# A change to a kernel

A Trainium2 kernel in raw Bass. Each change is traced through the code before it is run; then its result is given, and at the end why.

## The reference

~~~python
import numpy as np
import jax
import jax.numpy as jnp
def _softmax(x, axis=-1):
    return jax.nn.softmax(x, axis=axis)
def _gelu(x):
    return jax.nn.gelu(x, approximate=True)
def _silu(x):
    return jax.nn.silu(x)
def _sigmoid(x):
    return jax.nn.sigmoid(x)
def _layernorm(x, axis=-1, eps=1e-05):
    m = jnp.mean(x, axis=axis, keepdims=True)
    v = jnp.var(x, axis=axis, keepdims=True)
    return (x - m) / jnp.sqrt(v + eps)
def _scatter_add(tgt, idx, src, axis=0):
    return tgt.at[idx].add(src)
def _segment_sum(src, seg, n):
    return jax.ops.segment_sum(src, seg, n)
kernel_name = 'mk_gnn_ffn_d1_gnn_r8_6e35b1'
def setup_inputs(seed: int=0):
    np.random.seed(seed)
    _w = jnp.asarray
    def _rec_inputs():
        import jax
        import jax.numpy as jnp
        _gk = jax.random.key(seed)
        x = -0.0003019 + 1 * jax.random.normal(jax.random.fold_in(_gk, 1), (1250, 1024), jnp.float32)
        src = jax.random.randint(jax.random.fold_in(_gk, 2), (20000,), 0, 1250, jnp.int32)
        dst = jnp.minimum((1250 * jax.random.uniform(jax.random.fold_in(_gk, 3), (20000,)) ** 2.0).astype(jnp.int32), 9999)
        _o = jnp.argsort(dst, stable=True)
        src = src[_o]
        dst = dst[_o]
        return (x, src, dst)
    x, src, dst = _rec_inputs()
    def _L0_gnn_setup():
        import jax, jax.numpy as jnp
        import numpy as np
        N = 2500
        E = 40000
        D_IN = 1024
        D_OUT = 1024
        key = jax.random.key(seed)
        k1, k2, k3, k4 = jax.random.split(key, 4)
        x = jax.random.normal(k1, (N, D_IN), dtype=jnp.float32)
        edge_index = jax.random.randint(k2, (2, E), 0, N, dtype=jnp.int64)
        W = jax.random.normal(k3, (D_OUT, D_IN), dtype=jnp.float32) * (1.0 / np.sqrt(D_IN))
        b = jax.random.normal(k4, (D_OUT,), dtype=jnp.float32) * 0.01
        return {'x': x, 'edge_index': edge_index, 'W': W, 'b': b}
    _L0_gnn_all = _L0_gnn_setup()
    _L0_gnn_in = {k: v for k, v in _L0_gnn_all.items() if k in ('W', 'b')}
    del _L0_gnn_all
    def _L0_ffn_setup():
        import jax, jax.numpy as jnp
        import numpy as np
        EPS = 1e-05
        def _quantize(W):
            gamma = jnp.mean(jnp.abs(W))
            return jnp.clip(jnp.round(W / (gamma + EPS)), -1.0, 1.0)
        key = jax.random.key(seed)
        k_x, k_w1, k_b1, k_w2, k_b2 = jax.random.split(key, 5)
        n_embd = 1024
        d_ff = 4 * n_embd
        B, S = (4, 512)
        bound1 = 1.0 / np.sqrt(n_embd)
        bound2 = 1.0 / np.sqrt(d_ff)
        x = jax.random.normal(k_x, (B, S, n_embd), dtype=jnp.float32)
        W1 = jax.random.uniform(k_w1, (d_ff, n_embd), jnp.float32, -bound1, bound1)
        b1 = jax.random.uniform(k_b1, (d_ff,), jnp.float32, -bound1, bound1)
        W2 = jax.random.uniform(k_w2, (n_embd, d_ff), jnp.float32, -bound2, bound2)
        b2 = jax.random.uniform(k_b2, (n_embd,), jnp.float32, -bound2, bound2)
        return {'x': x, 'W1': W1, 'b1': b1, 'W2': W2, 'b2': b2}
    _L0_ffn_all = _L0_ffn_setup()
    _L0_ffn_in = {k: v for k, v in _L0_ffn_all.items() if k in ('W1', 'b1', 'W2', 'b2')}
    del _L0_ffn_all
    return {'x': x, 'src': src, 'dst': dst, 'L0_gnn_W': _L0_gnn_in['W'], 'L0_gnn_b': _L0_gnn_in['b'], 'L0_ffn_W1': _L0_ffn_in['W1'], 'L0_ffn_b1': _L0_ffn_in['b1'], 'L0_ffn_W2': _L0_ffn_in['W2'], 'L0_ffn_b2': _L0_ffn_in['b2']}
def reference(x, src, dst, L0_gnn_W, L0_gnn_b, L0_ffn_W1, L0_ffn_b1, L0_ffn_W2, L0_ffn_b2):
    import jax
    import jax.numpy as jnp
    def _L0_gnn_ref(x, edge_index, W, b):
        import jax, jax.numpy as jnp
        import numpy as np
        N = 2500
        E = 40000
        D_IN = 1024
        D_OUT = 1024
        num_nodes = x.shape[0]
        self_idx = jnp.arange(num_nodes, dtype=edge_index.dtype)
        ei = jnp.concatenate([edge_index, jnp.stack([self_idx, self_idx], axis=0)], axis=1)
        row, col = (ei[0], ei[1])
        h = jnp.einsum('nd,od->no', x, W) + b
        deg = jnp.zeros((num_nodes,), dtype=h.dtype).at[row].add(1.0)
        deg_inv_sqrt = deg ** (-0.5)
        norm = deg_inv_sqrt[row] * deg_inv_sqrt[col]
        msg = norm[:, None] * h[col]
        out = jax.ops.segment_sum(msg, row, num_segments=num_nodes)
        return out
    def _L0_ffn_ref(x, W1, b1, W2, b2):
        import jax, jax.numpy as jnp
        import numpy as np
        EPS = 1e-05
        def _quantize(W):
            gamma = jnp.mean(jnp.abs(W))
            return jnp.clip(jnp.round(W / (gamma + EPS)), -1.0, 1.0)
        Wq1 = _quantize(W1)
        Wq2 = _quantize(W2)
        h = jax.nn.relu(jnp.einsum('bsd,fd->bsf', x, Wq1) + b1)
        out = jnp.einsum('bsf,df->bsd', h, Wq2) + b2
        return out
    edge_index = jnp.stack([src, dst])
    x = x + _L0_gnn_ref(_layernorm(x, axis=-1), edge_index, L0_gnn_W, L0_gnn_b)
    x = x + _L0_ffn_ref(_layernorm(x, axis=-1)[None], L0_ffn_W1, L0_ffn_b1, L0_ffn_W2, L0_ffn_b2)[0]
    return x
_drawn_inputs = setup_inputs
def setup_inputs(seed=0):
    import zlib
    import numpy as np
    out = dict(_drawn_inputs(seed))
    spreads = {}
    factors = {'L0_gnn_b': 7.337, 'L0_ffn_b1': 64.0, 'L0_ffn_b2': 64.0}
    for name, (base, spread) in spreads.items():
        noise = np.random.default_rng([zlib.crc32(name.encode()), seed]).standard_normal(out[name].shape)
        drawn = base * np.exp(spread * noise) if base else spread * noise
        out[name] = jnp.asarray(drawn.astype(out[name].dtype))
    for name, factor in factors.items():
        out[name] = (out[name] * factor).astype(out[name].dtype)
    return out
~~~

## The kernel

This version passes the check below. Parts that the changes do not touch are left out, as marked.

~~~python
from contextlib import ExitStack
import concourse.bass as bass
from concourse import mybir
F32 = mybir.dt.float32
F16 = mybir.dt.float16
BF16 = mybir.dt.bfloat16
F8 = mybir.dt.float8e4
I32 = mybir.dt.int32
ALU = mybir.AluOpType
ACT = mybir.ActivationFunctionType
AX = mybir.AxisListType
P = 128
NODES = 1250
EDGES = 20000
D = 1024
F = 4096
TILE = 125
NT = NODES // TILE
ET = EDGES // TILE
GROUP = 4
EG = ET // GROUP
KD = D // P
KF = F // P
HALF = D // 2
EPS = 1e-5
LNS = float(2 ** 10)
TOP = float(2 ** 14)
EXACT16 = 2048
DIGIT = 256.0
DIGIT_MAX = 127
EXPONENT = 0x7F800000
ROUND = 12582912.0
THIRD = 417
THIRDS = 3
COLS = THIRD * THIRDS
SLOT_S, SLOT_D = THIRD + 1, TILE + 1
SLOTS = 4 * GROUP
MAX_STEPS = EG // 2
FIELD_BITS = 7
FIELD = 2 ** FIELD_BITS
SHIFT = NT * MAX_STEPS + 2 * NT
BLOCKS = ((0, 500), (500, 500), (1000, 250))
WCH = D
NCH = D * F // (P * WCH)
WG_LOADS = 4
WG_K = KD // WG_LOADS
WG_BEFORE = 3
RAW = 3
DEG_TILES = 16
DEG_CHUNKS = ET // DEG_TILES
DEG_RING = 6
A_WG = 2 * KD * NODES
A_SIZE = A_WG + 2 * KD * D
A_SRC = 4 * KD * TILE
A_DST = A_SRC + (SLOTS + 1) * SLOT_S
A_DIGITS = A_DST + SLOTS * SLOT_D + SLOTS % 2
B_H = 0
B_C = 2 * NT * D
B_CLO = B_C + NT * COLS
B_IOTA = B_CLO + NT * COLS // 2 + 1
B_IDX = B_IOTA + THIRD + 1
B_IOTA_DST = B_IDX + 2 * 4 * (ET + NT)
B_REST = B_IOTA_DST + TILE * GROUP
B_W2 = 0
B_HID = KF * D // 2
B_SIZE = B_HID + KF * 2 * BLOCKS[0][1]
TURN_BANK, H_BANK, C_BANK, SUM_BANK = 0, 2, 4, 7
AGG_BANKS = (4, 2)
UP_BANKS = (6, 7, 2, 3)
DOWN_BANKS = (4, 0)
def gnn_ffn(nc, x, src_t, dst_t, dst_g, wg_t, bg, w1_t, b1, w2_t, b2, out):
    ctx = ExitStack()
    with ctx:
        def sb(name, shape, dt):
            return ctx.enter_context(nc.sbuf_tensor(name, shape, dt))
        def sem(name):
            return ctx.enter_context(nc.semaphore(name))
        area_a = sb("area_a", [P, A_SIZE], F16)
        area_b = sb("area_b", [P, B_SIZE], F16)
        xt = sb("xt", [P, 2, D], F32)
        xn = sb("xn", [P, 2, D], F32)
        ev = sb("ev", [P, 2, D], F32)
# ... lines 83 to 86 left out
        pcol = sb("pcol", [P, 1], F32)
        b1s = sb("b1s", [P, KF], F32)
        small = sb("small", [P, 96], F32)
        small_i = sb("small_i", [P, NT + 2], I32)
        ps = ctx.enter_context(nc.psum_tensor("ps", [P, 8, 512], F32))
        x1b = nc.dram_tensor("x1b", (NODES, D), F32).ap()
        ln_t = area_a[:, 0:A_WG].rearrange("p (s k n) -> p s k n", s=2, k=KD)
        ln_r = area_a[:, 0:A_SRC].rearrange("p (u s k n) -> p u s k n", u=2, s=2, k=KD)
        wg = area_a[:, A_WG:A_SIZE].rearrange("p (s k n) -> p s k n", s=2, k=KD)
        wg_junk = area_a[:, A_WG:A_SIZE].bitcast(BF16)
# ... lines 97 to 108 left out
        iota = area_b[:, B_IOTA:B_IOTA + THIRD]
        idx = area_b[:, B_IDX:B_IOTA_DST].bitcast(F32).rearrange("p (a c) -> p a c", a=4)
        src_col, src_third, src_value = idx[:, 0, :], idx[:, 1, :], idx[:, 2, :]
        dst_16 = idx[:, 3, 0:ET // 2].bitcast(F16)
        dst_rel = idx[:, 3, ET // 2:ET].bitcast(F16)
        iota_dst = area_b[:, B_IOTA_DST:B_REST].rearrange("p (n g) -> p n g", g=GROUP)
        hot_size = DEG_TILES * TILE
        hot_lo = area_b[:, B_C:B_C + DEG_RING * hot_size].rearrange("p (r n c) -> p r n c", r=DEG_RING, c=DEG_TILES)
        b_rep = B_C + DEG_RING * hot_size
        iota_rep = area_b[:, b_rep:b_rep + hot_size].rearrange("p (n c) -> p n c", c=DEG_TILES)
        hot_hi = area_b[:, b_rep + hot_size:b_rep + hot_size + ET * NT].rearrange("p (c n) -> p c n", c=ET)
        src_lo = area_b[:, b_rep + hot_size + ET * NT:b_rep + hot_size + ET * NT + ET]
        ident16 = area_b[:, B_REST:B_REST + P]
        wabs = area_b[:, B_REST + P:B_REST + P + 4 * NCH].bitcast(F32).rearrange(
            "p (w m) -> p w m", w=2)
        b_run = B_REST + P + 4 * NCH
        run = area_b[:, b_run:b_run + 8 * (NT + 1)].bitcast(F32).rearrange("p (a s t) -> p a s t", a=2, s=2)
        tile_start = area_b[:, b_run + 8 * (NT + 1):b_run + 8 * (NT + 1) + 2 * NT].bitcast(F32)
        idx_i = ev[:, 0, 0:2 * ET].bitcast(I32)
        idx_g = ev[:, 0, 2 * ET:2 * ET + EDGES // EG].bitcast(I32)
        src_hi = ev[:, 1, 0:ET]
        src_f = ev[:, 1, ET:2 * ET + NT]
        w2q = area_b[:, B_W2:B_HID].bitcast(F8).rearrange("p (f n) -> p f n", f=KF)
        hid = area_b[:, B_HID:B_SIZE].rearrange("p (f s n) -> p f s n", f=KF, s=2)
        entry = sb("entry", [P, NT + 1], F32)
        def col(a, n=1):
            return small[:, a:a + n]
# ... lines 136 to 138 left out
        deg, dinv = col(62, NT), col(72, NT)
        h_scale, out_scale = rel_a, rel_b
        peak, peak_all = col(82), col(83)
        deg_max = col(1)
# ... lines 143 to 163 left out
        consts_done, table_done = sem("consts_done"), sem("table_done")
        squares_done, squares_in, squares_sum = sem("squares_done"), sem("squares_in"), sem("squares_sum")
        sumsq_done, root_done, scales_done = sem("sumsq_done"), sem("root_done"), sem("scales_done")
        eps_set = sem("eps_set")
        wg_hi_done, wg_done = sem("wg_hi_done"), sem("wg_done")
        hot_done, hot_used = sem("hot_done"), sem("hot_used")
        deg_done, deg_root, peak_in, peak_done, degrees_done = (
            sem("deg_done"), sem("deg_root"), sem("peak_in"), sem("peak_done"), sem("degrees_done"))
# ... lines 172 to 190 left out
        def load_tile(eng, t):
            entry = eng.value_load(small_i[0:1, t:t + 1], min_val=0, max_val=FIELD ** 2 * 4 * FIELD - 1)
            return (eng.snap(entry >> 2 * FIELD_BITS, min_val=0, max_val=4 * FIELD - 1),
                    [eng.snap((entry >> FIELD_BITS) & FIELD - 1, min_val=0, max_val=FIELD - 1),
                     eng.snap(entry & FIELD - 1, min_val=0, max_val=FIELD - 1)])
        def bases(eng, base, before, end):
            return [base, eng.snap(base + end[0] * 2 - before[1] * 2, min_val=0, max_val=8 * FIELD)]
        def load_peak(eng):
            return eng.value_load(small_i[0:1, NT + 1:NT + 2], min_val=0, max_val=EDGES + 1)
        def edge_tile(base, step, half):
            return nc.s_assert_within((base + step * 2 + (half - SHIFT)) * GROUP, 0, ET - GROUP,
                                      skip_runtime_bounds_check_because="first + 2 steps <= EG by the table")
        def passes_before(before, end, r):
            return before * (THIRDS - 1 - r) + end * r
        def norm(k, s):
            if k < NT:
                return ln_r[:, k % 2, s, :, :]
            return ln_t[:, s, :, (k - NT) * TILE:(k - NT + 1) * TILE]
        def relu_tile(u, number):
            return xn[:, u // 2, (u % 2) * HALF:(u % 2) * HALF + number].unsqueeze(1)
        SUMS = [7] * 6 + [6] * 3 + [4]
        QUANTS = [3] * 8 + [2, 1]
        EARLY = sum(QUANTS)
# ... lines 214 to 226 left out
        def chunk_src(n):
            w, m = n // NCH, n % NCH
            if w:
                return w2_t[m * P:(m + 1) * P, :]
            q, k = m // KD, m % KD
            return w1_t[k * P:(k + 1) * P, q * WCH:(q + 1) * WCH]
        def wait_chunk(eng, kind, n):
            at = place[kind, n]
            eng.wait_ge(raw_in[slot_of[at]], 16 * slot_use[at])
            return stages[slot_of[at]]
        def quantised(n):
            w, m = n // NCH, n % NCH
            if w:
                return w2q[:, m, :]
            q, k = m // KD, m % KD
            return w1q[:, k, q * WCH:(q + 1) * WCH]
        def BESIDE(f):
            return min(EARLY + 1 + -(-f * (2 * NCH - EARLY) // KF), 2 * NCH)
        block = ctx.enter_context(nc.Block())
        def store_out(sp, i):
            sp.wait_ge(out_done, i + 3)
            sp.dma_start(out[i * TILE:(i + 1) * TILE, :], ev[0:TILE, i % 2, :]).then_inc(stored[i % 2], 16)
        @block.sync
        def _(sp):
            sent = [0]
            def load_chunk():
                n = sent[0]
                if slot_last[n] is not None:
                    kind, last = order[slot_last[n]]
                    sp.wait_ge(w_summed if kind == "sum" else w_quant, last + 1)
                elif slot_of[n] > RAW:
                    sp.wait_ge(x1b_stored[slot_of[n] - RAW - 1], 16 * NT // 2)
                sp.dma_start(stages[slot_of[n]], chunk_src(order[n][1])).then_inc(raw_in[slot_of[n]], 16)
                sent[0] += 1
            def load_x(k):
                t = k % NT
                if 2 <= k < NT + 2:
                    sp.wait_ge(xn_done, k - 1)
                elif k >= NT + 2:
                    sp.wait_ge(x1_done, k - NT - 1)
                sp.dma_start(xt[0:TILE, k % 2, :], x[t * TILE:(t + 1) * TILE, :]).then_inc(x_in[k % 2], 16)
            sp.dma_start(idx_i[0:TILE, 0:ET], src_t).then_inc(edges_in, 16)
            sp.dma_start(idx_i[0:TILE, ET:2 * ET], dst_t).then_inc(edges_in, 16)
            sp.dma_start(idx_g[0:EG, :], dst_g).then_inc(edges_in, 16)
            for s in range(WG_LOADS):
                if s == 2:
                    load_x(0)
                sp.dma_start(wg_raw[:, s * WG_K:(s + 1) * WG_K, :],
                             wg_t[s * WG_K * P:(s + 1) * WG_K * P, :].rearrange("(k p) n -> p k n", p=P)
                             ).then_inc(wg_in[s], 16)
            sp.dma_start(brow[:, :], bg.partition_broadcast(P)).then_inc(bg_in, 16)
            sp.dma_start(b1s[:, :], b1).then_inc(b1_in, 16)
            load_x(1)
            for t in range(NT):
                if t + 2 < NT:
                    load_x(t + 2)
                if t == NT - 1:
                    load_x(NT)
                    load_x(NT + 1)
                for _ in range(SUMS[t]):
                    load_chunk()
            sp.wait_ge(h_out, NT)
            sp.dma_start(brow[:, :], b2.partition_broadcast(P)).then_inc(b2_in, 16)
            for i in range(NT):
                if 1 <= i < NT - 1:
# ... lines 292 to 308 left out
            for s in range(2):
                sp.wait_ge(stored[s], 16 * NT // 2)
        @block.gpsimd
        def _(pool):
            nc.gpsimd.iota(tile_start[:, :], pattern=[[TILE, NT]], base=0, channel_multiplier=0,
                           allow_small_or_imprecise_dtypes=True).then_inc(pcol_done, 1)
            nc.gpsimd.iota(pcol[:, :], pattern=[[1, 1]], base=0, channel_multiplier=1,
                           allow_small_or_imprecise_dtypes=True).then_inc(pcol_done, 1)
            nc.gpsimd.iota(iota[:, :], pattern=[[1, THIRD]], base=0, channel_multiplier=0,
                           allow_small_or_imprecise_dtypes=True).then_inc(iota_done, 1)
            nc.gpsimd.iota(iota_dst[:, :, :], pattern=[[1, TILE], [0, GROUP]], base=0, channel_multiplier=0,
                           allow_small_or_imprecise_dtypes=True)
            nc.gpsimd.iota(iota_rep[:, :, :], pattern=[[1, TILE], [0, DEG_TILES]], base=0, channel_multiplier=0,
                           allow_small_or_imprecise_dtypes=True).then_inc(iota_done, 1)
            pool.wait_ge(votes_in, 1)
            nc.gpsimd.partition_all_reduce(voted, votes, P, bass.bass_isa.ReduceOp.max).then_inc(votes_done, 1)
            pool.wait_ge(peak_in, 1)
            nc.gpsimd.partition_all_reduce(peak_all, peak, P, bass.bass_isa.ReduceOp.max).then_inc(peak_done, 1)
            for k in range(KD):
                pool.wait_ge(wg_hi_done, k + 1)
                nc.gpsimd.tensor_tensor(wg[:, 1, k, :], wg_raw[:, k, :], wg[:, 0, k, :],
                                        ALU.subtract).then_inc(wg_done, 1)
            def ln_low(k):
                pool.wait_ge(turned_hi, k + 1)
                nc.gpsimd.tensor_tensor(
                    norm(k, 1), xn[:, k % 2, 0:KD * TILE].rearrange("p (b n) -> p b n", b=KD),
                    norm(k, 0), ALU.subtract).then_inc(ln_done, 1)
            def h_parts(t):
                pool.wait_ge(h_scaled, t + 1)
                nc.gpsimd.tensor_copy(h[0:TILE, 0, t, :], ev[0:TILE, t % 2, :]).then_inc(h_hi, 1)
                pool.wait_ge(h_hi, t + 1)
                nc.gpsimd.tensor_tensor(h[0:TILE, 1, t, :], ev[0:TILE, t % 2, :], h[0:TILE, 0, t, :],
                                        ALU.subtract).then_inc(h_ready, 1)
            ln_low(0)
            pool.wait_ge(degrees_done, 1)
            largest = load_peak(pool)
            for t in range(NT):
                if t >= 1:
                    h_parts(t - 1)
                with pool.If(largest <= DIGIT_MAX):
                    pool.wait_ge(c_split, t + 1)
                    nc.gpsimd.tensor_tensor(digits[0:TILE, t % 2, 1, :], digits[0:TILE, t % 2, 1, :],
                                            ct[0:TILE, t, THIRD:2 * THIRD], ALU.subtract).then_inc(c_low, 1)
                if t + 1 < NT:
                    ln_low(t + 1)
            h_parts(NT - 1)
            pool.wait_ge(b2_in, 16)
            for i in range(NT):
                if i == NT - 1:
# ... lines 358 to 361 left out
                pool.wait_ge(x1b_done, i + 1)
                pool.dma_start(x1b[i * TILE:(i + 1) * TILE, :], ev[0:TILE, i % 2, :]).then_inc(x1b_stored[i % 2], 16)
                if 1 <= i < NT - 1:
                    ln_low(NT + i - 1)
            ln_low(2 * NT - 1)
        @block.scalar
        def _(act):
            def ln_std(k):
                act.wait_ge(var_done, k + 1)
                nc.scalar.activation(std[0:TILE, k % 2:k % 2 + 1], mean_var[0:TILE, k % 2, 1:2], ACT.Sqrt,
                                     scale=LNS ** -2, bias=eps[0:TILE, :]).then_inc(std_done, 1)
            def ln_hi(k):
                act.wait_ge(turned, k + 1)
                turned_ps = ps[:, TURN_BANK:TURN_BANK + 2, 0:4 * TILE]
                nc.scalar.activation(xn[:, k % 2, 0:KD * TILE].rearrange("p (a n) -> p a n", a=2), turned_ps, ACT.Copy)
                if k == NT:
                    act.wait_ge(h_done, NT)
                nc.scalar.activation(norm(k, 0).rearrange("p (a b) n -> p a b n", a=2),
                                     turned_ps.rearrange("p a (b n) -> p a b n", b=4),
                                     ACT.Copy).then_inc(turned_hi, 1)
# ... lines 382 to 397 left out
            act.wait_ge(scales_done, 1)
            for k in range(KD):
                if k == WG_BEFORE:
                    act.wait_ge(deg_done, 1)
                    nc.scalar.activation(dinv[0:TILE, :], deg[0:TILE, :], ACT.Sqrt).then_inc(deg_root, 1)
                nc.scalar.activation(wg[:, 0, k, :], wg_raw[:, k, :], ACT.Copy, scale=s_w).then_inc(wg_scaled, 1)
                act.wait_ge(wg_scaled, 2 * k + 1)
# ... lines 405 to 408 left out
            ln_std(1)
            def sum_chunks(first, number):
                for n in range(first, first + number):
                    chunk = wait_chunk(act, "sum", n)
                    nc.scalar.activation(chunk, chunk, ACT.Abs,
                                         accum_out=wabs[:, n // NCH, n % NCH:n % NCH + 1]).then_inc(w_summed, 1)
            def h_scale_up(t):
                act.wait_ge(h_out, t + 1)
                nc.scalar.activation(ev[0:TILE, t % 2, :], ev[0:TILE, t % 2, :], ACT.Copy,
                                     scale=h_scale[0:TILE, t:t + 1]).then_inc(h_scaled, 1)
            act.wait_ge(hot_used, DEG_CHUNKS)
            act.wait_ge(degrees_done, 1)
            largest = load_peak(act)
            n = 0
            for t in range(NT):
                if t >= 1:
                    h_scale_up(t - 1)
                if t + 2 < NT:
                    ln_std(t + 2)
                if t + 1 < NT:
                    ln_hi(t + 1)
                with act.If(largest <= DIGIT_MAX):
                    act.wait_ge(c_split, t + 1)
                    nc.scalar.activation(ct[0:TILE, t, 2 * THIRD:COLS], digits[0:TILE, t % 2, 0, :], ACT.Copy,
                                         scale=1.0 / DIGIT)
                    act.wait_ge(c_low, t + 1)
                    nc.scalar.activation(ct[0:TILE, t, 0:THIRD], digits[0:TILE, t % 2, 1, :], ACT.Copy,
                                         scale=DIGIT).then_inc(c_hi, 1)
                with act.If(largest > DIGIT_MAX):
                    act.wait_ge(c_done, t + 1)
                    for r in range(THIRDS):
                        last = nc.scalar.activation(ct[0:TILE, t, r * THIRD:(r + 1) * THIRD],
                                                    ps[0:TILE, C_BANK + r, 0:THIRD], ACT.Copy)
                    last.then_inc(c_hi, 1)
                sum_chunks(n, SUMS[t])
                n += SUMS[t]
            h_scale_up(NT - 1)
            def signs(m):
                w = m // NCH
                if m == 0:
                    act.wait_ge(thr_done, 1)
                    act.wait_ge(h_done, NT)
                if m == NCH:
                    act.wait_ge(thr_done, 2)
                    act.wait_ge(agg_done, NT)
                nc.scalar.activation(quantised(m), wait_chunk(act, "quant", m), ACT.Sign,
                                     bias=thr[:, w:w + 1], saturate=False).then_inc(w_sign, 1)
# ... lines 456 to 463 left out
            def hid_high(before, f, u, number):
                act.wait_ge(up_done, before + 1)
                act.wait_ge(relu_free, before + 1)
                r = relu_tile(u, number)
                nc.scalar.activation(r, ps[:, UP_BANKS[u], 0:number].unsqueeze(1), ACT.Relu,
                                     scale=s_psum_hid, bias=b1s[:, bass.ds(f, 1)]).then_inc(up_free, 1)
                act.wait_ge(up_free, before + 5)
                nc.scalar.activation(hid[:, bass.ds(f, 1), 0, 0:number], r, ACT.Copy).then_inc(hid_hi, 1)
# ... lines 472 to 489 left out
        def _(dve):
            steps, parts = [0], [0]
            def settle(ins):
                steps[0] += 1
                ins.then_inc(dve_step, 1)
                dve.wait_ge(dve_step, steps[0])
# ... lines 496 to 515 left out
            def split(ins):
                ins.then_inc(parted, 1)
                parts[0] += 1
                dve.wait_ge(parted, parts[0])
            def ln_stats(k):
                s = k % 2
                if k < NT:
                    dve.wait_ge(x_in[s], 16 * (k // 2 + 1))
                    rows = xt[0:TILE, s, :]
                else:
                    rows = ev[0:TILE, s, :]
                for b in range(2):
                    last = nc.vector.bn_stats(stats[0:TILE, s, 6 * b:6 * b + 6], rows[:, b * HALF:(b + 1) * HALF])
                settle(last)
                nc.vector.bn_aggr(mean_var[0:TILE, s, :], stats[0:TILE, s, :]).then_inc(var_done, 1)
            def ln_apply(k):
                s = k % 2
                dve.wait_ge(std_done, k + 1)
                settle(nc.vector.reciprocal(rstd[0:TILE, s:s + 1], std[0:TILE, s:s + 1]))
                if k >= 2:
                    dve.wait_ge(ln_done, k - 1)
                rows = xt[0:TILE, s, :] if k < NT else ev[0:TILE, s, :]
                nc.vector.tensor_scalar(xn[0:TILE, s, :], rows, mean_var[0:TILE, s, 0:1], rstd[0:TILE, s:s + 1],
                                        ALU.subtract, ALU.mult).then_inc(xn_done, 1)
            dve.wait_ge(iota_done, 2)
            nc.vector.tensor_scalar(ident[:, :], iota[:, 0:P], pcol[:, :], None, ALU.is_equal)
            nc.vector.tensor_scalar(ident16[:, :], iota[:, 0:P], pcol[:, :], None,
                                    ALU.is_equal).then_inc(consts_done, 1)
            settle(nc.vector.tensor_scalar(src_hi[0:TILE, :], src_f[0:TILE, 0:ET], 1.0 / TILE, 0.5 / TILE - 0.5,
                                           ALU.mult, ALU.add))
            settle(nc.vector.tensor_scalar(src_hi[0:TILE, :], src_hi[0:TILE, :], ROUND, -ROUND, ALU.add, ALU.add))
            settle(nc.vector.scalar_tensor_tensor(src_lo[0:TILE, :], src_hi[0:TILE, :], -float(TILE),
                                                  src_f[0:TILE, 0:ET], ALU.mult, ALU.add))
            nc.vector.tensor_tensor(hot_hi[0:TILE, :, :],
                                    iota[0:TILE, 0:NT].unsqueeze(1).broadcast_to((TILE, ET, NT)),
                                    src_hi[0:TILE, :].unsqueeze(2).broadcast_to((TILE, ET, NT)), ALU.is_equal)
            def degree_chunk(c):
                if c >= DEG_RING:
                    dve.wait_ge(hot_used, c - DEG_RING + 1)
                nc.vector.tensor_tensor(
                    hot_lo[0:TILE, c % DEG_RING, :, :], iota_rep[0:TILE, :, :],
                    src_lo[0:TILE, c * DEG_TILES:(c + 1) * DEG_TILES].unsqueeze(1).broadcast_to((TILE, TILE, DEG_TILES)),
                    ALU.is_equal).then_inc(hot_done, 1)
            def square_sums():
                dve.wait_ge(squares_done, WG_LOADS + 2)
                nc.vector.tensor_copy(part[:, 1:2], part[:, 2:3])
                nc.vector.tensor_reduce(part[:, 0:1], wg_sq[:, :], AX.X, ALU.add).then_inc(squares_in, 1)
            for c in range(DEG_CHUNKS):
                degree_chunk(c)
            dve.wait_ge(votes_done, 1)
            last_group, first_group = voted[:, 0:NT], voted[:, NT:2 * NT]
            settle(nc.vector.tensor_scalar(first_group, first_group, -1.0, float(EG), ALU.mult, ALU.add))
            settle(nc.vector.tensor_tensor(last_group, last_group, first_group, ALU.subtract))
# ... lines 569 to 589 left out
            settle(nc.vector.scalar_tensor_tensor(entry[:, :], entry[:, :], float(FIELD), run[:, a, 0, :], ALU.mult, ALU.add))
            nc.vector.scalar_tensor_tensor(small_i[:, 0:NT + 1], entry[:, :], float(FIELD), run[:, a, 1, :],
                                           ALU.mult, ALU.add).then_inc(table_done, 1)
            square_sums()
            ln_stats(0)
            dve.wait_ge(squares_sum, 1)
            nc.vector.tensor_copy(sumsq[:, 0:2], ps[:, H_BANK + 1, 0:2])
# ... lines 597 to 609 left out
            settle(nc.vector.tensor_scalar(s_psum_hid, back[:, 2:3], TOP / LNS, None, ALU.mult))
            nc.vector.tensor_scalar(b1s[:, :], b1s[:, :], s_hid, None, ALU.mult).then_inc(scales_done, 1)
            ln_apply(0)
            settle(nc.vector.tensor_scalar(src_third[0:TILE, :], src_f[0:TILE, :], float(THIRD), None, ALU.is_ge))
            settle(nc.vector.tensor_scalar(src_col[0:TILE, :], src_f[0:TILE, :], 2.0 * THIRD, None, ALU.is_ge))
            nc.vector.tensor_scalar(src_value[0:TILE, :], src_third[0:TILE, :], 1.0 - 1.0 / DIGIT, 1.0 / DIGIT,
                                    ALU.mult, ALU.add)
            settle(nc.vector.tensor_tensor(src_third[0:TILE, :], src_third[0:TILE, :], src_col[0:TILE, :], ALU.add))
            settle(nc.vector.scalar_tensor_tensor(src_value[0:TILE, :], src_col[0:TILE, :], DIGIT - 1.0,
                                                  src_value[0:TILE, :], ALU.mult, ALU.add))
            settle(nc.vector.scalar_tensor_tensor(src_col[0:TILE, :], src_third[0:TILE, :], -float(THIRD),
                                                  src_f[0:TILE, :], ALU.mult, ALU.add))
            dve.wait_ge(hot_used, DEG_CHUNKS)
            settle(nc.vector.tensor_scalar(deg[0:TILE, :], ps[0:TILE, SUM_BANK, 0:NT], 1.0, None, ALU.add))
            nc.vector.memset(peak, 0.0)
            settle(nc.vector.tensor_reduce(deg_max[0:TILE, :], deg[0:TILE, :], AX.X, ALU.max))
            nc.vector.tensor_copy(peak[0:TILE, :], deg_max[0:TILE, :]).then_inc(peak_in, 1)
            dve.wait_ge(peak_in, 1)
            dve.sem_inc(deg_done, 1)
            first_base, before = load_tile(dve, 0)[0], [0, 0]
            next_base, end = load_tile(dve, 1)
            base = bases(dve, first_base, before, end)
            dve.wait_ge(peak_done, 1)
            nc.vector.tensor_copy(small_i[:, NT + 1:NT + 2], peak_all).then_inc(degrees_done, 1)
            def weight_sum(w):
                dve.wait_ge(w_summed, NCH * (w + 1))
                nc.vector.tensor_reduce(part[:, w:w + 1], wabs[:, w, :], AX.X, ALU.add).then_inc(w_sum_in, 1)
            def threshold(w):
                dve.wait_ge(w_sum, w + 1)
                settle(nc.vector.tensor_scalar(thr[:, w:w + 1], ps[:, SUM_BANK, w:w + 1], 1.0 / (D * F), EPS,
                                               ALU.mult, ALU.add))
                nc.vector.tensor_scalar(thr[:, w:w + 1], thr[:, w:w + 1], 0.5, None, ALU.mult).then_inc(thr_done, 1)
            def h_leave(t):
                dve.wait_ge(h_done, t + 1)
                if t == 0:
                    dve.wait_ge(bg_in, 16)
                if t >= 2:
                    dve.wait_ge(h_ready, t - 1)
                for b in range(2):
                    last = nc.vector.scalar_tensor_tensor(
                        ev[0:TILE, t % 2, b * HALF:(b + 1) * HALF], ps[0:TILE, H_BANK + b, :], s_psum_h[0:TILE, :],
                        brow[0:TILE, b * HALF:(b + 1) * HALF], ALU.mult, ALU.add)
                last.then_inc(h_out, 1)
# ... lines 653 to 668 left out
            def self_hot(n):
                if n:
                    dve.wait_ge(self_used, n)
                nc.vector.tensor_scalar(one_self[0:TILE, :], iota[0:TILE, :], src_col[0:TILE, ET + t:ET + t + 1],
                                        src_value[0:TILE, ET + t:ET + t + 1],
                                        ALU.is_equal, ALU.mult).then_inc(self_done, 1)
# ... lines 675 to 739 left out
            def quantise(m):
                w, chunk = m // NCH, stages[slot_of[place["quant", m]]]
                dve.wait_ge(w_sign, m + 1)
                nc.vector.scalar_tensor_tensor(quantised(m), chunk, thr[:, w:w + 1], quantised(m),
                                               ALU.is_gt, ALU.min, saturate=False).then_inc(w_quant, 1)
# ... lines 745 to 765 left out
            def hid_low(before, f, u, number):
                dve.wait_ge(hid_hi, before + 1)
                nc.vector.tensor_tensor(hid[:, bass.ds(f, 1), 1, 0:number], relu_tile(u, number),
                                        hid[:, bass.ds(f, 1), 0, 0:number], ALU.subtract).then_inc(relu_free, 1)
            for b, (first, number) in enumerate(BLOCKS):
# ... lines 771 to 783 left out
                for i in range(first // TILE, (first + number) // TILE):
# ... lines 785 to 790 left out
                    for c in range(2):
                        last = nc.vector.scalar_tensor_tensor(
                            ev[0:TILE, i % 2, c * HALF:(c + 1) * HALF], ps[0:TILE, DOWN_BANKS[i % 2] + c, :],
                            i_hid[0:TILE, :], xt[0:TILE, i % 2, c * HALF:(c + 1) * HALF], ALU.mult, ALU.add)
                    last.then_inc(out_done, 1)
        @block.tensor
        def _(pe):
# ... lines 798 to 802 left out
            pe.sem_inc(out_done, 2)
            pe.wait_ge(consts_done, 1)
            for c in range(ET):
                chunk = c // DEG_TILES
                if c % DEG_TILES == 0:
                    pe.wait_ge(hot_done, chunk + 1)
                last = nc.tensor.matmul(ps[0:TILE, SUM_BANK, 0:NT], hot_lo[0:TILE, chunk % DEG_RING, :, c % DEG_TILES],
                                        hot_hi[0:TILE, c, :], start=(c == 0), stop=(c == ET - 1))
                if c % DEG_TILES == DEG_TILES - 1:
                    last.then_inc(hot_used, 1)
                if chunk == DEG_CHUNKS - 3 and c % DEG_TILES == DEG_TILES - 1:
                    pe.wait_ge(squares_in, 1)
                    nc.tensor.matmul(ps[:, H_BANK + 1, 0:2], ones[:, :], part[:, 0:2], start=True,
                                     stop=True).then_inc(squares_sum, 1)
            def turn(k):
                pe.wait_ge(xn_done, k + 1)
                if k >= 1:
                    pe.wait_ge(turned_hi, k)
                for b in range(KD):
                    last = nc.tensor.transpose(ps[:, TURN_BANK + b // 4, (b % 4) * TILE:(b % 4 + 1) * TILE],
                                               xn[0:TILE, k % 2, b * P:(b + 1) * P], ident[0:TILE, 0:TILE])
                last.then_inc(turned, 1)
            turn(0)
            pe.wait_ge(table_done, 1)
# ... lines 827 to 843 left out
            def self_counts(n, bank):
                pe.wait_ge(self_done, n + 1)
                nc.tensor.matmul(ps[0:TILE, bank, 0:THIRD], ident16[0:TILE, 0:TILE], one_self[0:TILE, :],
                                 start=True, stop=False, skip_group_check=True).then_inc(self_used, 1)
            def edge_counts(start, end, s, waited, bank):
                with pe.Fori(start, end) as step:
                    for v in range(2):
                        pe.wait_ge(hot[s][v], waited + step + 1)
                        for g in range(GROUP):
                            slot = (2 * s + v) * GROUP + g
                            last = nc.tensor.matmul(ps[0:TILE, bank, 0:THIRD], one_dst[0:TILE, 2 * s + v, :, g],
                                                    one_src[0:TILE, slot, :], start=False, stop=False,
                                                    skip_group_check=True)
                        last.then_inc(hot_free[s][v], 1)
# ... lines 858 to 881 left out
            def weight_total(w):
                pe.wait_ge(w_sum_in, w + 1)
                nc.tensor.matmul(ps[:, SUM_BANK, w:w + 1], ones[:, :], part[:, w:w + 1], start=True,
                                 stop=True).then_inc(w_sum, 1)
            weight_total(0)
            def aggregate(i, counts, j, start, stop):
                for s in range(2):
                    for c in range(2):
                        last = nc.tensor.matmul(ps[0:TILE, AGG_BANKS[i % 2] + c, :],
                                                counts[0:TILE, j, i * TILE:(i + 1) * TILE],
                                                h[0:TILE, s, j, c * HALF:(c + 1) * HALF],
                                                start=(start and s == 0), stop=(stop and s == 1),
                                                skip_group_check=True)
                return last
            pe.wait_ge(c_hi, NT)
            pe.wait_ge(c_out, NT)
            def aggregate_tiles(i, tiles):
                for j in tiles:
                    last = aggregate(i, ct, j, j == 0, j == NT - 1)
                    if i == 1 and j == 2:
                        weight_total(1)
                    if j == NT - 2:
                        with pe.If(largest > EXACT16):
                            for jj in range(NT - 1):
                                aggregate(i, ct_lo, jj, False, False)
                    if j == NT - 1:
                        last.then_inc(agg_done, 1)
# ... lines 909 to 963 left out
_INS = ["x", "src_t", "dst_t", "dst_g", "wg_t", "bg", "w1_t", "b1", "w2_t", "b2"]
def kernel(x, src, dst, L0_gnn_W, L0_gnn_b, L0_ffn_W1, L0_ffn_b1, L0_ffn_W2, L0_ffn_b2):
# ... lines 966 to 982 left out
    args = [nc.dram_tensor(n, arrays[n].shape, mybir.dt.from_np(arrays[n].dtype), kind="ExternalInput").ap()
            for n in _INS]
    out = nc.dram_tensor("out", (NODES, D), F32, kind="ExternalOutput").ap()
# ... lines 986 to 989 left out
~~~

## The check

Each version is built for the chip and then run in the instruction-level simulator with its race detector on. The run must end, and the outputs must be finite and agree with the reference within bounds. A version can fail by a data race, a semaphore race, a deadlock, NaN or inf, wrong values, a read of memory that it has not written, or a refusal by the build. The simulator fills memory that was never written with NaN and refuses most reads of bytes that still belong to an earlier tile. The race detector takes semaphore waits and drains, with what follows from them, as order. Queue order serves between TensorE's matmuls and transposes, except in the row-tile case below; on another engine it does not order a compute instruction's write after an earlier compute instruction's read, whatever the distance. It also counts as data races, when nothing orders them, two engines on one PSUM bank and 32-partition quadrant, reads included; two matmuls from different row tiles of one tiling mode into one bank and quadrant; and two Pool instructions in which different Q7 cores both read or both write the same 16 partitions, the cores being counted from each operand's start partition. A wait on an engine's compute instruction covers its earlier compute instructions. Most reads of SBUF or PSUM bytes last written under another tensor's name are refused, padding included.

## Change 1, to the kernel above

~~~diff
--- before.py
+++ after.py
@@ -44,11 +44,12 @@
 NCH = D * F // (P * WCH)
 WG_LOADS = 4
 WG_K = KD // WG_LOADS
-WG_BEFORE = 3
+WG_BEFORE = 6
 RAW = 3
-DEG_TILES = 16
+LOW = 32
+HIGH = -(-NODES // LOW)
+DEG_TILES = 32
 DEG_CHUNKS = ET // DEG_TILES
-DEG_RING = 6
 A_WG = 2 * KD * NODES
 A_SIZE = A_WG + 2 * KD * D
 A_SRC = 4 * KD * TILE
@@ -87,9 +88,11 @@
         pcol = sb("pcol", [P, 1], F32)
         b1s = sb("b1s", [P, KF], F32)
         small = sb("small", [P, 96], F32)
+        deg_rows = sb("deg_rows", [HIGH, LOW], F32)
         small_i = sb("small_i", [P, NT + 2], I32)
         ps = ctx.enter_context(nc.psum_tensor("ps", [P, 8, 512], F32))
         x1b = nc.dram_tensor("x1b", (NODES, D), F32).ap()
+        degrees = nc.dram_tensor("degrees", (HIGH * LOW, 1), F32).ap()
         ln_t = area_a[:, 0:A_WG].rearrange("p (s k n) -> p s k n", s=2, k=KD)
         ln_r = area_a[:, 0:A_SRC].rearrange("p (u s k n) -> p u s k n", u=2, s=2, k=KD)
         wg = area_a[:, A_WG:A_SIZE].rearrange("p (s k n) -> p s k n", s=2, k=KD)
@@ -112,12 +115,14 @@
         dst_16 = idx[:, 3, 0:ET // 2].bitcast(F16)
         dst_rel = idx[:, 3, ET // 2:ET].bitcast(F16)
         iota_dst = area_b[:, B_IOTA_DST:B_REST].rearrange("p (n g) -> p n g", g=GROUP)
-        hot_size = DEG_TILES * TILE
-        hot_lo = area_b[:, B_C:B_C + DEG_RING * hot_size].rearrange("p (r n c) -> p r n c", r=DEG_RING, c=DEG_TILES)
-        b_rep = B_C + DEG_RING * hot_size
-        iota_rep = area_b[:, b_rep:b_rep + hot_size].rearrange("p (n c) -> p n c", c=DEG_TILES)
-        hot_hi = area_b[:, b_rep + hot_size:b_rep + hot_size + ET * NT].rearrange("p (c n) -> p c n", c=ET)
-        src_lo = area_b[:, b_rep + hot_size + ET * NT:b_rep + hot_size + ET * NT + ET]
+        b_hi = B_C + DEG_CHUNKS * LOW * DEG_TILES
+        b_rep = b_hi + DEG_CHUNKS * HIGH * DEG_TILES
+        b_src = b_rep + HIGH * DEG_TILES
+        hot_lo = area_b[:, B_C:b_hi].rearrange("p (r n c) -> p r n c", r=DEG_CHUNKS, c=DEG_TILES)
+        hot_hi = area_b[:, b_hi:b_rep].rearrange("p (r n c) -> p r n c", r=DEG_CHUNKS, c=DEG_TILES)
+        iota_rep = area_b[:, b_rep:b_src].rearrange("p (n c) -> p n c", c=DEG_TILES)
+        src_lo = area_b[:, b_src:b_src + ET]
+        src_hi = area_b[:, b_src + ET:b_src + 2 * ET]
         ident16 = area_b[:, B_REST:B_REST + P]
         wabs = area_b[:, B_REST + P:B_REST + P + 4 * NCH].bitcast(F32).rearrange(
             "p (w m) -> p w m", w=2)
@@ -126,7 +131,6 @@
         tile_start = area_b[:, b_run + 8 * (NT + 1):b_run + 8 * (NT + 1) + 2 * NT].bitcast(F32)
         idx_i = ev[:, 0, 0:2 * ET].bitcast(I32)
         idx_g = ev[:, 0, 2 * ET:2 * ET + EDGES // EG].bitcast(I32)
-        src_hi = ev[:, 1, 0:ET]
         src_f = ev[:, 1, ET:2 * ET + NT]
         w2q = area_b[:, B_W2:B_HID].bitcast(F8).rearrange("p (f n) -> p f n", f=KF)
         hid = area_b[:, B_HID:B_SIZE].rearrange("p (f s n) -> p f s n", f=KF, s=2)
@@ -164,7 +168,7 @@
         consts_done, table_done = sem("consts_done"), sem("table_done")
         squares_done, squares_in, squares_sum = sem("squares_done"), sem("squares_in"), sem("squares_sum")
         sumsq_done, root_done, scales_done = sem("sumsq_done"), sem("root_done"), sem("scales_done")
-        eps_set = sem("eps_set")
+        eps_set, deg_stored, deg_in = sem("eps_set"), sem("deg_stored"), sem("deg_in")
         wg_hi_done, wg_done = sem("wg_hi_done"), sem("wg_done")
         hot_done, hot_used = sem("hot_done"), sem("hot_used")
         deg_done, deg_root, peak_in, peak_done, degrees_done = (
@@ -277,13 +281,17 @@
             sp.dma_start(brow[:, :], bg.partition_broadcast(P)).then_inc(bg_in, 16)
             sp.dma_start(b1s[:, :], b1).then_inc(b1_in, 16)
             load_x(1)
+            sp.wait_ge(deg_done, 1)
+            sp.dma_start(degrees.rearrange("(p n) o -> p (n o)", n=LOW), deg_rows[:, :]).then_inc(deg_stored, 16)
+            sp.wait_ge(deg_stored, 16)
+            sp.dma_start(deg[0:TILE, :].unsqueeze(2), degrees[0:NODES, :].rearrange("(t p) o -> p t o", p=TILE),
+                         allow_slow_non_contiguous=True).then_inc(deg_in, 16)
             for t in range(NT):
-                if t + 2 < NT:
-                    load_x(t + 2)
-                if t == NT - 1:
-                    load_x(NT)
-                    load_x(NT + 1)
-                for _ in range(SUMS[t]):
+                if t == 0:
+                    load_x(2)
+                for n in range(SUMS[t]):
+                    if n == 3 and t < NT - 1:
+                        load_x(t + 3)
                     load_chunk()
             sp.wait_ge(h_out, NT)
             sp.dma_start(brow[:, :], b2.partition_broadcast(P)).then_inc(b2_in, 16)
@@ -318,7 +326,7 @@
                            allow_small_or_imprecise_dtypes=True).then_inc(iota_done, 1)
             nc.gpsimd.iota(iota_dst[:, :, :], pattern=[[1, TILE], [0, GROUP]], base=0, channel_multiplier=0,
                            allow_small_or_imprecise_dtypes=True)
-            nc.gpsimd.iota(iota_rep[:, :, :], pattern=[[1, TILE], [0, DEG_TILES]], base=0, channel_multiplier=0,
+            nc.gpsimd.iota(iota_rep[:, :, :], pattern=[[1, HIGH], [0, DEG_TILES]], base=0, channel_multiplier=0,
                            allow_small_or_imprecise_dtypes=True).then_inc(iota_done, 1)
             pool.wait_ge(votes_in, 1)
             nc.gpsimd.partition_all_reduce(voted, votes, P, bass.bass_isa.ReduceOp.max).then_inc(votes_done, 1)
@@ -343,7 +351,7 @@
             pool.wait_ge(degrees_done, 1)
             largest = load_peak(pool)
             for t in range(NT):
-                if t >= 1:
+                if 1 <= t < NT - 1:
                     h_parts(t - 1)
                 with pool.If(largest <= DIGIT_MAX):
                     pool.wait_ge(c_split, t + 1)
@@ -351,6 +359,7 @@
                                             ct[0:TILE, t, THIRD:2 * THIRD], ALU.subtract).then_inc(c_low, 1)
                 if t + 1 < NT:
                     ln_low(t + 1)
+            h_parts(NT - 2)
             h_parts(NT - 1)
             pool.wait_ge(b2_in, 16)
             for i in range(NT):
@@ -398,7 +407,7 @@
             act.wait_ge(scales_done, 1)
             for k in range(KD):
                 if k == WG_BEFORE:
-                    act.wait_ge(deg_done, 1)
+                    act.wait_ge(deg_in, 16)
                     nc.scalar.activation(dinv[0:TILE, :], deg[0:TILE, :], ACT.Sqrt).then_inc(deg_root, 1)
                 nc.scalar.activation(wg[:, 0, k, :], wg_raw[:, k, :], ACT.Copy, scale=s_w).then_inc(wg_scaled, 1)
                 act.wait_ge(wg_scaled, 2 * k + 1)
@@ -425,8 +434,10 @@
                     h_scale_up(t - 1)
                 if t + 2 < NT:
                     ln_std(t + 2)
+                sum_chunks(n, 2)
                 if t + 1 < NT:
                     ln_hi(t + 1)
+                sum_chunks(n + 2, 2)
                 with act.If(largest <= DIGIT_MAX):
                     act.wait_ge(c_split, t + 1)
                     nc.scalar.activation(ct[0:TILE, t, 2 * THIRD:COLS], digits[0:TILE, t % 2, 0, :], ACT.Copy,
@@ -440,7 +451,7 @@
                         last = nc.scalar.activation(ct[0:TILE, t, r * THIRD:(r + 1) * THIRD],
                                                     ps[0:TILE, C_BANK + r, 0:THIRD], ACT.Copy)
                     last.then_inc(c_hi, 1)
-                sum_chunks(n, SUMS[t])
+                sum_chunks(n + 4, SUMS[t] - 4)
                 n += SUMS[t]
             h_scale_up(NT - 1)
             def signs(m):
@@ -541,27 +552,32 @@
             nc.vector.tensor_scalar(ident[:, :], iota[:, 0:P], pcol[:, :], None, ALU.is_equal)
             nc.vector.tensor_scalar(ident16[:, :], iota[:, 0:P], pcol[:, :], None,
                                     ALU.is_equal).then_inc(consts_done, 1)
-            settle(nc.vector.tensor_scalar(src_hi[0:TILE, :], src_f[0:TILE, 0:ET], 1.0 / TILE, 0.5 / TILE - 0.5,
+            settle(nc.vector.tensor_scalar(src_hi[0:TILE, :], src_f[0:TILE, 0:ET], 1.0 / LOW, 0.5 / LOW - 0.5,
                                            ALU.mult, ALU.add))
             settle(nc.vector.tensor_scalar(src_hi[0:TILE, :], src_hi[0:TILE, :], ROUND, -ROUND, ALU.add, ALU.add))
-            settle(nc.vector.scalar_tensor_tensor(src_lo[0:TILE, :], src_hi[0:TILE, :], -float(TILE),
+            settle(nc.vector.scalar_tensor_tensor(src_lo[0:TILE, :], src_hi[0:TILE, :], -float(LOW),
                                                   src_f[0:TILE, 0:ET], ALU.mult, ALU.add))
-            nc.vector.tensor_tensor(hot_hi[0:TILE, :, :],
-                                    iota[0:TILE, 0:NT].unsqueeze(1).broadcast_to((TILE, ET, NT)),
-                                    src_hi[0:TILE, :].unsqueeze(2).broadcast_to((TILE, ET, NT)), ALU.is_equal)
             def degree_chunk(c):
-                if c >= DEG_RING:
-                    dve.wait_ge(hot_used, c - DEG_RING + 1)
-                nc.vector.tensor_tensor(
-                    hot_lo[0:TILE, c % DEG_RING, :, :], iota_rep[0:TILE, :, :],
-                    src_lo[0:TILE, c * DEG_TILES:(c + 1) * DEG_TILES].unsqueeze(1).broadcast_to((TILE, TILE, DEG_TILES)),
-                    ALU.is_equal).then_inc(hot_done, 1)
+                for hots, part_of in ((hot_lo, src_lo), (hot_hi, src_hi)):
+                    n = hots.shape[2]
+                    last = nc.vector.tensor_tensor(
+                        hots[0:TILE, c, :, :], iota_rep[0:TILE, 0:n, :],
+                        part_of[0:TILE, c * DEG_TILES:(c + 1) * DEG_TILES].unsqueeze(1).broadcast_to(
+                            (TILE, n, DEG_TILES)), ALU.is_equal)
+                last.then_inc(hot_done, 1)
             def square_sums():
                 dve.wait_ge(squares_done, WG_LOADS + 2)
                 nc.vector.tensor_copy(part[:, 1:2], part[:, 2:3])
                 nc.vector.tensor_reduce(part[:, 0:1], wg_sq[:, :], AX.X, ALU.add).then_inc(squares_in, 1)
             for c in range(DEG_CHUNKS):
                 degree_chunk(c)
+            dve.wait_ge(hot_used, DEG_CHUNKS)
+            nc.vector.tensor_scalar(deg_rows[0:HIGH, :], ps[0:HIGH, SUM_BANK, 0:LOW], 1.0, None,
+                                    ALU.add).then_inc(deg_done, 1)
+            dve.wait_ge(deg_done, 1)
+            nc.vector.memset(peak, 0.0)
+            settle(nc.vector.tensor_reduce(deg_max[0:HIGH, :], deg_rows[0:HIGH, :], AX.X, ALU.max))
+            nc.vector.tensor_copy(peak[0:HIGH, :], deg_max[0:HIGH, :]).then_inc(peak_in, 1)
             dve.wait_ge(votes_done, 1)
             last_group, first_group = voted[:, 0:NT], voted[:, NT:2 * NT]
             settle(nc.vector.tensor_scalar(first_group, first_group, -1.0, float(EG), ALU.mult, ALU.add))
@@ -590,6 +606,15 @@
             settle(nc.vector.scalar_tensor_tensor(entry[:, :], entry[:, :], float(FIELD), run[:, a, 0, :], ALU.mult, ALU.add))
             nc.vector.scalar_tensor_tensor(small_i[:, 0:NT + 1], entry[:, :], float(FIELD), run[:, a, 1, :],
                                            ALU.mult, ALU.add).then_inc(table_done, 1)
+            settle(nc.vector.tensor_scalar(src_third[0:TILE, :], src_f[0:TILE, :], float(THIRD), None, ALU.is_ge))
+            settle(nc.vector.tensor_scalar(src_col[0:TILE, :], src_f[0:TILE, :], 2.0 * THIRD, None, ALU.is_ge))
+            nc.vector.tensor_scalar(src_value[0:TILE, :], src_third[0:TILE, :], 1.0 - 1.0 / DIGIT, 1.0 / DIGIT,
+                                    ALU.mult, ALU.add)
+            settle(nc.vector.tensor_tensor(src_third[0:TILE, :], src_third[0:TILE, :], src_col[0:TILE, :], ALU.add))
+            settle(nc.vector.scalar_tensor_tensor(src_value[0:TILE, :], src_col[0:TILE, :], DIGIT - 1.0,
+                                                  src_value[0:TILE, :], ALU.mult, ALU.add))
+            settle(nc.vector.scalar_tensor_tensor(src_col[0:TILE, :], src_third[0:TILE, :], -float(THIRD),
+                                                  src_f[0:TILE, :], ALU.mult, ALU.add))
             square_sums()
             ln_stats(0)
             dve.wait_ge(squares_sum, 1)
@@ -610,22 +635,6 @@
             settle(nc.vector.tensor_scalar(s_psum_hid, back[:, 2:3], TOP / LNS, None, ALU.mult))
             nc.vector.tensor_scalar(b1s[:, :], b1s[:, :], s_hid, None, ALU.mult).then_inc(scales_done, 1)
             ln_apply(0)
-            settle(nc.vector.tensor_scalar(src_third[0:TILE, :], src_f[0:TILE, :], float(THIRD), None, ALU.is_ge))
-            settle(nc.vector.tensor_scalar(src_col[0:TILE, :], src_f[0:TILE, :], 2.0 * THIRD, None, ALU.is_ge))
-            nc.vector.tensor_scalar(src_value[0:TILE, :], src_third[0:TILE, :], 1.0 - 1.0 / DIGIT, 1.0 / DIGIT,
-                                    ALU.mult, ALU.add)
-            settle(nc.vector.tensor_tensor(src_third[0:TILE, :], src_third[0:TILE, :], src_col[0:TILE, :], ALU.add))
-            settle(nc.vector.scalar_tensor_tensor(src_value[0:TILE, :], src_col[0:TILE, :], DIGIT - 1.0,
-                                                  src_value[0:TILE, :], ALU.mult, ALU.add))
-            settle(nc.vector.scalar_tensor_tensor(src_col[0:TILE, :], src_third[0:TILE, :], -float(THIRD),
-                                                  src_f[0:TILE, :], ALU.mult, ALU.add))
-            dve.wait_ge(hot_used, DEG_CHUNKS)
-            settle(nc.vector.tensor_scalar(deg[0:TILE, :], ps[0:TILE, SUM_BANK, 0:NT], 1.0, None, ALU.add))
-            nc.vector.memset(peak, 0.0)
-            settle(nc.vector.tensor_reduce(deg_max[0:TILE, :], deg[0:TILE, :], AX.X, ALU.max))
-            nc.vector.tensor_copy(peak[0:TILE, :], deg_max[0:TILE, :]).then_inc(peak_in, 1)
-            dve.wait_ge(peak_in, 1)
-            dve.sem_inc(deg_done, 1)
             first_base, before = load_tile(dve, 0)[0], [0, 0]
             next_base, end = load_tile(dve, 1)
             base = bases(dve, first_base, before, end)
@@ -803,14 +812,14 @@
             pe.sem_inc(out_done, 2)
             pe.wait_ge(consts_done, 1)
             for c in range(ET):
-                chunk = c // DEG_TILES
-                if c % DEG_TILES == 0:
+                chunk, n = c // DEG_TILES, c % DEG_TILES
+                if n == 0:
                     pe.wait_ge(hot_done, chunk + 1)
-                last = nc.tensor.matmul(ps[0:TILE, SUM_BANK, 0:NT], hot_lo[0:TILE, chunk % DEG_RING, :, c % DEG_TILES],
-                                        hot_hi[0:TILE, c, :], start=(c == 0), stop=(c == ET - 1))
+                last = nc.tensor.matmul(ps[0:HIGH, SUM_BANK, 0:LOW], hot_hi[0:TILE, chunk, :, n],
+                                        hot_lo[0:TILE, chunk, :, n], start=(c == 0), stop=(c == ET - 1))
                 if c % DEG_TILES == DEG_TILES - 1:
                     last.then_inc(hot_used, 1)
-                if chunk == DEG_CHUNKS - 3 and c % DEG_TILES == DEG_TILES - 1:
+                if c == ET - 1:
                     pe.wait_ge(squares_in, 1)
                     nc.tensor.matmul(ps[:, H_BANK + 1, 0:2], ones[:, :], part[:, 0:2], start=True,
                                      stop=True).then_inc(squares_sum, 1)
~~~

### Trace

1. The hunks in order.
- Constants: WG_BEFORE 3 to 6, LOW = 32, HIGH = 40, DEG_TILES 32, DEG_CHUNKS 160 // 32 = 5; DEG_RING goes.
- New SBUF `deg_rows` [40, 32] F32 and DRAM `degrees` (1280, 1).
- Views in area_b: hot_lo, hot_hi, iota_rep, src_lo, and src_hi moved there from `ev[:, 1, 0:ET]`.
- Semaphores deg_stored and deg_in.
- Sync: degree round trip through DRAM, load_x placed inside the chunk loop.
- Pool: iota_rep over HIGH values, h_parts(8) delayed.
- Scalar: the Sqrt waits on deg_in; sum_chunks is split 2 / 2 / rest.
- Vector: split by 32, degree_chunk makes both one-hots, degree block and source-column block move earlier.
- Tensor: operands swapped, output ps[0:40, 7, 0:32]; squares matmul after c = 159.

2. Area layout, in F16 elements from B_C: hot_lo 5·32·32 = 5120, hot_hi 5·40·32 = 6400, iota_rep 1280, src_lo and src_hi 160 each, total 13120. B_IOTA lies 12510 + 6255 + 1 = 18766 past B_C. The new views stay below iota and ident16. Each chunk now has its own slot, so dropping the `hot_used` ring wait exposes no reuse.

3. One-hots by trip. Chunk 0 takes columns 0:32, chunk 2 takes 64:96, chunk 4 takes 128:160. `iota_rep[0:TILE, 0:n, :]` holds 0..31 or 0..39, written by Pool before iota_done reaches 2, which Vector waits for. `last.then_inc(hot_done, 1)` sits on the second write; by the check's rule a wait on it covers the first. The matmul has K = 125, M = 40, N = 32, and yields ps[h, l]. It is legal and lies within bank 7. Start is at c = 0, stop at 159.

4. Could PE and Vector lock? PE increments hot_used to 5 at c = 159, then waits for squares_in. Vector waits for hot_used 5, builds the table, then runs square_sums. No cycle: the increment precedes PE's wait.

5. Degree round trip. Vector writes deg_rows with deg_done 1. Sync waits for it, stores 1280 values, waits for deg_stored 16, and reloads `degrees[0:NODES]` as (125, 10, 1). Node n = 32h + l is at flat index n, and the reload puts 125t + p at column t, which matches deg. The Trainium skill's DMA page asks for exactly this full-count semaphore wait between dependent DMAs. Scalar waits for deg_in 16 before reading deg. Every value read was stored. The peak block memsets all partitions, settles the reduce behind it, then copies 40 rows. deg_max is col(1); its neighbours in small are in omitted lines, so nothing is claimed about them.

6. Could Sync's load order starve Scalar? Trip t = 0: load_x(2) needs xn_done 1 (ln_apply(0)). Chunks 0, 1, 2 are issued, then load_x(3) needs xn_done 2, then chunk 3. Scalar needs chunks 0 and 1 before ln_hi(1), and chunk 3 only after it; ln_hi(1) itself needs xn_done 2. Middle trip t = 4: load_x(7) needs xn_done 6, which ln_hi(5) also needs. Trip t = 8: load_x(11) needs xn_done 10, as ln_hi(9) does. At t = 9 SUMS is 4, so the last sum_chunks gets 0. Loads 2..11 are each issued once. The order holds.

7. Pool delay. h_leave(9) waits for h_ready 8, given by h_parts(7) in trip 8. h_parts(8) and h_parts(9) follow the loop. Slot 0 of ev is not rewritten by h_leave after t = 8. Nothing in the printed loop waits on it; one_hots is partly left out.

8. Source-column block. It reads src_f in ev slot 1 columns 160 upward, before any h_leave writes ev. Its settles travel with it.

9. The moved src_hi. Before, `src_hi = ev[:, 1, 0:ET]` was F32. Now it is `area_b[:, b_src + ET:b_src + 2 * ET]` with no bitcast, hence F16. The final integers 0..39 fit, but does the unrounded intermediate? The first instruction writes src/32 + 0.5/32 − 0.5 into src_hi itself. With src = 32h + l this equals h + (2l − 31)/64, an odd multiple of 1/64.

10. F16 spacing is 1/64 in [16, 32) and finer below, so those values are exact. In [32, 64) the spacing is 1/32, so every such value is a tie.
- src = 0: −0.484375, rounds to 0. Correct.
- src = 640 (h = 20, l = 0): 19.515625, exact, rounds to 20. Correct.
- src = 1024 (h = 32, l = 0): 31.515625, exact, gives 32.
- src = 1056 (h = 33, l = 0): 32.515625 = 1040.5/32, and tie to even stores 1040/32 = 32.5.

11. The second instruction adds ROUND = 12582912, where F32 spacing is 1. 12582944.5 ties to 12582944; subtracting gives 32, not 33. Then src_lo = 1056 − 32·32 = 32. `hot_lo` compares against 0..31, so no column matches and the edge is not counted at all.

12. Other end, src = 1087 (h = 33, l = 31): 33.484375 = 1071.5/32 is stored as 1072/32 = 33.5; adding ROUND ties to 34, and src_lo = −1, again no match. Even h comes out right: 1055 gives 32.5, then 32. For odd h ≥ 33 both ends fail: nodes 1056, 1087, 1120, 1151, 1184, 1215, 1248. Does anything later repair this? deg is ps + 1.0 and feeds the Sqrt directly; no printed line recounts it.

13. Size of the effect. Sources are uniform, 20000/1250 = 16 per node, so these seven nodes get degree 1 instead of about 17. Their deg^(−1/2) is 1 instead of about 0.24, their GNN rows are scaled about four times, and every row that takes one of them as neighbour gets an over-weighted message. The second layer norm and the ternary FFN carry that into the output rows. All numbers stay finite, since degree is at least 1.

14. Weighing. Orders, space and waits traced above close; the omitted parts leave some residue. The rounding fault is arithmetic, independent of schedule, and meets about 112 edges. The forecast is that the run ends with finite but wrong values.

Verdict before the run: it gives wrong values (chance of passing: 7 in 100).

### Result

The version gave wrong values.

~~~text
output 0 (1250, 1024): relative error 5.507e-02 (under 2e-2 is asked for); farthest at (1056, 1005): 1506.4771728515625 for -1482.013671875
~~~

## Trying a fix

Steps 9 to 13 found it: row 1056, farthest in output 0 at column 1005, is the first of step 11's miscounted nodes. The F16 `src_hi` holds an unrounded quotient. The repair can supply an F32 intermediate; `ev[:, 1, 0:ET]`, its former place, suffices.

~~~diff
--- before.py
+++ after.py
@@ -132,4 +132,5 @@
         idx_i = ev[:, 0, 0:2 * ET].bitcast(I32)
         idx_g = ev[:, 0, 2 * ET:2 * ET + EDGES // EG].bitcast(I32)
+        src_quot = ev[:, 1, 0:ET]
         src_f = ev[:, 1, ET:2 * ET + NT]
         w2q = area_b[:, B_W2:B_HID].bitcast(F8).rearrange("p (f n) -> p f n", f=KF)
@@ -553,7 +554,7 @@
             nc.vector.tensor_scalar(ident16[:, :], iota[:, 0:P], pcol[:, :], None,
                                     ALU.is_equal).then_inc(consts_done, 1)
-            settle(nc.vector.tensor_scalar(src_hi[0:TILE, :], src_f[0:TILE, 0:ET], 1.0 / LOW, 0.5 / LOW - 0.5,
+            settle(nc.vector.tensor_scalar(src_quot[0:TILE, :], src_f[0:TILE, 0:ET], 1.0 / LOW, 0.5 / LOW - 0.5,
                                            ALU.mult, ALU.add))
-            settle(nc.vector.tensor_scalar(src_hi[0:TILE, :], src_hi[0:TILE, :], ROUND, -ROUND, ALU.add, ALU.add))
+            settle(nc.vector.tensor_scalar(src_hi[0:TILE, :], src_quot[0:TILE, :], ROUND, -ROUND, ALU.add, ALU.add))
             settle(nc.vector.scalar_tensor_tensor(src_lo[0:TILE, :], src_hi[0:TILE, :], -float(LOW),
                                                   src_f[0:TILE, 0:ET], ALU.mult, ALU.add))
~~~

F32 holds every h + (2l − 31)/64 exactly, never a tie, so adding and subtracting ROUND gives h; 0..39 and 0..31 then fit F16. The scratch was written at this same point in the passing kernel, and its last read is now settled before the one-hots. No space or semaphore count changes. What remains is a second fault in left-out lines, hidden behind the wrong values, which seems unlikely. Chance of passing: 92 in 100.

The patched version passed the check.

The pass confirms that the degree counts now give outputs within bounds; the patched version was not run on a chip. The patch cures the fault: the rounding now reads an F32 quotient, and the F16 `src_hi` receives only integers. It takes back one part of the move, as `ev[:, 1, 0:ET]` serves as scratch again. No printed line shows a second place to mend. The change's other hunks were not tested one by one. Step 11 works out node 1056 alone; the list of miscounted nodes, of which it is the first, stands in step 12.

## Why change 1 failed

A value that is to be rounded must sit in a format that keeps it off the tie, unless the tie goes to the right integer, as it does here for even h. Before the change the F32 slice of `ev` did so. The rule comes from the code's dtypes and F16 spacing; the Trainium skill's VectorE page adds that compute is FP32 internally. A chip would be harmed too, given round-to-nearest-even on the F16 write.

The trace in hindsight. The forecast before the first run was right. Step 9 found the change of dtype, and steps 10 to 12 worked out the rounding. The seven nodes recount correctly: l = 0 for h = 33, 35, 37, 39 and l = 31 for h = 33, 35, 37.

Step 13 is false in "their GNN rows are scaled about four times". That factor, about 4.1, holds for the neighbour terms; the self-loop term carries deg^(−1/2) twice and grows about 17 times.

Steps 5 and 7 left `small`'s omitted neighbours and `one_hots` open. The patched version shares those parts, so the check found no fault there.

To carry over. When a scratch view moves to a buffer of another dtype, follow every intermediate stored in it, not just the final integers. For a round-by-large-constant step, test values near a half at the top of the range against the new format's spacing.
